# A change to a kernel

A Trainium2 kernel in raw Bass. Each change is traced through the code before it is run; then its result is given, and at the end why.

## The inputs

From the reference program:

~~~python
kernel_name = 'mk_adaln_d1_jaxref_r2_8aa7f7'
_drawn_inputs = setup_inputs
def setup_inputs(seed: int=0):
    np.random.seed(seed)
    _w = jnp.asarray
    def _L0_attn_setup():
        import jax, jax.numpy as jnp
        import numpy as np
        B, S, E, H = (2, 1024, 1024, 16)
        D = E // H
        key = jax.random.key(seed)
        ks = jax.random.split(key, 5)
        scale = 0.02
        return {'x': jax.random.normal(ks[0], (B, S, E), dtype=jnp.float32), 'Wq': jax.random.normal(ks[1], (E, E), dtype=jnp.float32) * scale, 'Wk': jax.random.normal(ks[2], (E, E), dtype=jnp.float32) * scale, 'Wv': jax.random.normal(ks[3], (E, E), dtype=jnp.float32) * scale, 'Wo': jax.random.normal(ks[4], (E, E), dtype=jnp.float32) * scale, 'bo': jnp.zeros((E,), dtype=jnp.float32)}
    _L0_attn_in = _L0_attn_setup()
    def _L0_ffn_setup():
        import jax, jax.numpy as jnp
        import numpy as np
        K = 2
        SCALING = 16.0 / 16.0
        key = jax.random.key(seed)
        ks = jax.random.split(key, 7)
        B, T, D, O, E, R = (2, 2048, 1024, 1024, 8, 16)
        return {'x': jax.random.normal(ks[0], (B, T, D), dtype=jnp.float32), 'W': jax.random.normal(ks[1], (O, D), dtype=jnp.float32) * (1.0 / np.sqrt(D)), 'b': jax.random.normal(ks[2], (O,), dtype=jnp.float32) * 0.02, 'lora_A': jax.random.normal(ks[3], (E, R, D), dtype=jnp.float32) * (1.0 / np.sqrt(D)), 'lora_B': jax.random.normal(ks[4], (E, O, R), dtype=jnp.float32) * 0.02, 'gate_w': jax.random.normal(ks[5], (E, D), dtype=jnp.float32) * 0.02, 'gate_b': jax.random.normal(ks[6], (E,), dtype=jnp.float32) * 0.02}
    _L0_ffn_in = _L0_ffn_setup()
    _L0_c = _w((lambda *s: np.random.randn(*s).astype(np.float32) * 0.05)(4, 1024))
    _L0_wmod = _w((lambda *s: np.random.randn(*s).astype(np.float32) * 0.05)(1024, 6 * 1024) * 1024 ** (-0.5))
    _d = {'L0_attn_x': _L0_attn_in['x'], 'L0_attn_Wq': _L0_attn_in['Wq'], 'L0_attn_Wk': _L0_attn_in['Wk'], 'L0_attn_Wv': _L0_attn_in['Wv'], 'L0_attn_Wo': _L0_attn_in['Wo'], 'L0_attn_bo': _L0_attn_in['bo'], 'L0_ffn_W': _L0_ffn_in['W'], 'L0_ffn_b': _L0_ffn_in['b'], 'L0_ffn_lora_A': _L0_ffn_in['lora_A'], 'L0_ffn_lora_B': _L0_ffn_in['lora_B'], 'L0_ffn_gate_w': _L0_ffn_in['gate_w'], 'L0_ffn_gate_b': _L0_ffn_in['gate_b'], 'L0_c': _L0_c, 'L0_wmod': _L0_wmod}
    _x0 = _d['L0_attn_x']
    _d['L0_attn_x'] = jax.random.normal(jax.random.fold_in(jax.random.key(seed), 1), (4, 1024, 1024), dtype=_x0.dtype)
    del _x0
    return _d
def setup_inputs(seed=0):
    import zlib
    import numpy as np
    out = dict(_drawn_inputs(seed))
    spreads = {'L0_attn_bo': (0.0, 1.046)}
    factors = {'L0_attn_Wq': 8.0,
     'L0_attn_Wk': 8.0,
     'L0_attn_Wv': 5.798,
     'L0_attn_Wo': 5.807,
     'L0_ffn_b': 37.982,
     'L0_ffn_lora_A': 4.06,
     'L0_ffn_lora_B': 4.047,
     'L0_ffn_gate_w': 4.643,
     'L0_ffn_gate_b': 43.445}
    for name, (base, spread) in spreads.items():
        noise = np.random.default_rng([zlib.crc32(name.encode()), seed]).standard_normal(out[name].shape)
        drawn = base * np.exp(spread * noise) if base else spread * noise
        out[name] = jnp.asarray(drawn.astype(out[name].dtype))
    for name, factor in factors.items():
        out[name] = (out[name] * factor).astype(out[name].dtype)
    return out
~~~

## The kernel

This version passes the check below. Parts that the changes do not touch are left out, as marked.

~~~python
from contextlib import ExitStack
import concourse.bass as bass
from concourse import mybir
F32 = mybir.dt.float32
F32R = mybir.dt.float32r
BF16 = mybir.dt.bfloat16
I32 = mybir.dt.int32
U32 = mybir.dt.uint32
ALU = mybir.AluOpType
ACT = mybir.ActivationFunctionType
AX = mybir.AxisListType
P = 128
B, S, E = 4, 1024, 1024
H = 16
D = E // H
KT = E // P
TT = S // P
PAIRS = H // 2
NE, R = 8, 16
NAG = NE * R + NE
HALF = 512
EPS = 1e-5
QSCALE = D ** -0.5
MASKED = -3.0e38
RSQRT_MAGIC = 0x5F3759DF
NEWTON = 4
EARLY, LATE = (0, 1, 3, 4), (2, 5)
UNITS = 2 * TT
def unit_chunks(u):
    t = u % TT
    return [(k0, min(4, t + 1 - k0)) for k0 in range(0, t + 1, 4)]
CHUNK0 = [sum(len(unit_chunks(v)) for v in range(u)) for u in range(UNITS + 1)]
CHUNKS = CHUNK0[UNITS]
GROUPS = UNITS // 2
ZUNITS = 6
ZMM = KT * 3
SLOTS = UNITS + 3
LN_CHUNKS = 2 * KT
STAT_CHUNKS = 2 * TT
LATE_W = 2 * P
LATE_N = len(LATE) * E // LATE_W
LATE_RING = 4
LATE_SPLIT = {slot: n for n, slot in enumerate((3, 4, 5, 6, 8, 9, 11, 12))}
LATE_MM = {slot + 2: n for slot, n in LATE_SPLIT.items()}
WO_PLAN = {slot: k for k, slot in enumerate((7, 10, 13, 14, 15, 16, 17, 18))}
LN_FIRST, LN_END = 7, 15
PLAIN = [(0,(8,8,8)),(3,(8,8,8)),(6,(8,8,8)),(9,(7,7,10)),(12,(7,8,9)),(15,(9,8,7))]
ALONE = [(SLOTS + i, (24,)) for i in range(ZUNITS)]
AFTER_NORM = [(15, (12, 12)), (17, (12, 12))] + [(SLOTS + i, (24,)) for i in range(4)]
def parts_of(plan, slot):
    return [(unit, sum(counts[:slot - first]), sum(counts[:slot - first + 1]))
            for unit, (first, counts) in enumerate(plan) if 0 <= slot - first < len(counts)]
def second_bank(plan, unit):
    return plan[unit][0] >= SLOTS and unit % 2 == 0
def slots_of(plan):
    return max(SLOTS, plan[-1][0] + len(plan[-1][1]))
def slot_of(plan, unit):
    return plan[unit][0] + len(plan[unit][1]) - 1
assert all(sum(counts) == ZMM for plan in (PLAIN, ALONE, AFTER_NORM) for _, counts in plan)
def norm_statistics(eng, step, tiles, st, dm, mean, rstd, v, half_v, t):
    sums = mean
    spread = sums.rearrange("p (t o) -> p t o", o=1).broadcast_to([P, tiles, 4])
    step(eng.tensor_reduce(sums, st[:, :, :, 1], AX.X, ALU.add))
    step(eng.scalar_tensor_tensor(out=dm, in0=spread, scalar=0.25, in1=st[:, :, :, 1],
                                  op0=ALU.mult, op1=ALU.subtract))
    eng.tensor_scalar(mean, sums, 0.25, None, ALU.mult)
    step(eng.tensor_tensor(dm, dm, dm, ALU.mult))
# ... lines 68 to 73 left out
    for _ in range(NEWTON):
        if tiles == 1:
            step(eng.scalar_tensor_tensor(out=t, in0=rstd, scalar=half_v, in1=rstd, op0=ALU.mult, op1=ALU.mult))
        else:
            step(eng.tensor_tensor(t, rstd, rstd, ALU.mult))
            step(eng.tensor_tensor(t, t, half_v, ALU.mult))
        step(eng.scalar_tensor_tensor(out=rstd, in0=t, scalar=1.5, in1=rstd, op0=ALU.subtract, op1=ALU.mult))
def stat_steps(tiles):
    return 8 + (2 if tiles == 1 else 3) * NEWTON
def modulate(pe, out, c_split, w_hi, w_lo):
    for k in range(KT):
        pe.matmul(out, c_split[:, k, :], w_hi[:, k, :], start=k == 0, stop=False)
        last = pe.matmul(out, c_split[:, k, :], w_lo[:, k, :], start=False, stop=k == KT - 1)
    return last
def sum_transposed(pe, out, rows, select):
    for tile in range(rows.shape[1] // P):
        last = pe.matmul(out[:, tile, :], rows[:, tile * P:(tile + 1) * P], select, start=True, stop=True)
    return last
def modulation_weights(wmod, vector, part, width):
    c0 = vector * E + part * width
    return wmod[:, c0:c0 + width].rearrange("(k p) n -> p k n", p=P)
def modulation_phase(nc, x, cT, wmod, c_split, select, mod_cols, identf, xn, ring_at):
    CH = 2 * len(EARLY)
    RING = 4
    with ExitStack() as ctx:
        def sb(name, shape, dt=F32):
            return ctx.enter_context(nc.sbuf_tensor(name, shape, dt))
        def sem(name):
            return ctx.enter_context(nc.semaphore(name))
# ... lines 103 to 111 left out
        psR = ctx.enter_context(nc.psum_tensor("psR", [P, 2, HALF], F32))
        psM = ctx.enter_context(nc.psum_tensor("psM", [P, len(EARLY), KT, B], F32))
# ... lines 114 to 124 left out
        def _(sp):
            sp.dma_start(c_in[:, :, :], cT).then_inc(c_loaded, 16)
            for half in range(2):
                sp.dma_start(xn[:, 4 * half:4 * half + 4, :],
                             x.rearrange("b (t p) e -> b p t e", p=P)[0][:, 4 * half:4 * half + 4, :]
                             ).then_inc(x_loaded[half], 16)
            for n in range(CH):
                if n >= RING:
                    sp.wait_ge(chunk_done, n - RING + 1)
                sp.dma_start(w_in[:, n % RING, :, :], modulation_weights(wmod, EARLY[n // 2], n % 2, HALF)
                             ).then_inc(w_loaded[n % RING], 16)
        def split_lo(eng, n):
            eng.wait_ge(w_hi_done, n + 1)
            eng.tensor_tensor(out=w_lo[:, n % RING, :, :], in0=w_in[:, n % RING, :, :],
                              in1=w_hi[:, n % RING, :, :].bitcast(F32), op=ALU.subtract).then_inc(w_lo_done[n % 2], 1)
        @block.gpsimd
        def _(pool):
            pool.memset(identf[:, :], 0.0).then_inc(ident_zeroed, 1)
            pool.wait_ge(ident_zeroed, 1)
            pool.affine_select(out=identf[:, :], in_=identf[:, :], compare_op=ALU.not_equal, fill=1.0,
                               base=0, pattern=[[-1, P]], channel_multiplier=1).then_inc(ident_ready, 1)
            pool.wait_ge(ident_ready, 1)
            pool.tensor_tensor(out=select[:, 0:B], in0=identf[0:2 * B, 0:B], in1=identf[0:2 * B, B:2 * B], op=ALU.add
                               ).then_inc(select_ready, 1)
            for n in range(0, CH, 2):
                split_lo(pool, n)
# ... lines 151 to 182 left out
        def _(dve):
            chain = [0]
            def step(ins):
                chain[0] += 1
                ins.then_inc(dve_chain, 1)
                dve.wait_ge(dve_chain, chain[0])
# ... lines 189 to 205 left out
            for t in range(TT):
                dve.tensor_scalar(xn[:, t, :], xn[:, t, :], mean[:, t:t + 1], rstd[:, t:t + 1],
                                  ALU.subtract, ALU.mult).then_inc(all_written, 1)
            for n in range(1, CH, 2):
                split_lo(dve, n)
# ... lines 211 to 215 left out
def attention_phase(nc, x, wqkv, wmod, c_split, select, mod_cols, identf, gate_rows, ctxT, wo, Wo, wo_at, arena_at, xn, nb=B):
    with ExitStack() as ctx:
        def sb(name, shape, dt=F32):
            return ctx.enter_context(nc.sbuf_tensor(name, shape, dt))
        def sem(name):
            return ctx.enter_context(nc.semaphore(name))
        BYTES = 4 * 2 * S
# ... lines 223 to 233 left out
        W = [sb("W_hi", [P, 3, KT, P], F32R), sb("W_lo", [P, 3, KT, P], F32R)]
# ... lines 235 to 238 left out
        PT = [[sb(f"PT_{part}{g}", [P, 6 + 2 * g, 2 * P], F32R) for part in ("hi", "lo")] for g in range(2)]
# ... lines 240 to 256 left out
        def psum(name, shape):
            return ctx.enter_context(nc.psum_tensor(name, shape, F32))
# ... lines 259 to 284 left out
        def wait_norm_lo(eng, b, n):
            if isinstance(b, int):
                eng.wait_ge(ln0_lo[0], (n + 1) // 2)
                if n > 1:
                    eng.wait_ge(ln0_lo[1], n // 2)
            else:
                eng.wait_ge(lnlo_done, b * LN_CHUNKS + (n - LN_CHUNKS))
        def val(hk, per, n):
            h, k = hk
            return h * (2 * per) + (k * per + max(n, 0))
        def nxt(hk):
            return (hk[0], hk[1] + 1)
        def prev(hk):
            return (hk[0], hk[1] - 1)
# ... lines 299 to 301 left out
            def batch(b, last):
                with eng.Fori(0, 3) as c:
                    h = eng.snap(4 * b + c)
                    step((h, 0), (h, 1), 2 * c + 2, True)
                    step((h, 1), (h, 2), 2 * c + 3, True)
                h = 4 * b + 3
                step((h, 0), (h, 1), 0, not last, stats=None if last else b + 1)
                if last:
                    step((h, 1), None, None, False)
                else:
                    step((h, 1), (4 * b + 4, 0), 1, True, norm=b + 1)
# ... lines 313 to 318 left out
        def _(sp):
            def load_w(hk, pair, part):
                n = 3 * hk[1] + part
                if not (isinstance(hk[0], int) and val(hk, 3, part) < 2):
                    sp.wait_ge(w_ready, val(hk, 3, part - 1) if part else val(prev(hk), 3, 2))
                sp.dma_start(W_in[:, n % 2, :, :], wqkv[bass.ds(pair, 1), part, :, :, :] if not isinstance(pair, int)
                             else wqkv[pair:pair + 1, part, :, :, :]).then_inc(w_in[n % 2], 16)
            def load_x(b):
                xt = x.rearrange("b (t p) e -> b p t e", p=P)
                sp.wait_ge(ctx_done, b * (PAIRS * GROUPS) - GROUPS)
                for half in range(2):
                    sp.dma_start(xn[:, 4 * half:4 * half + 4, :],
                                 xt[bass.ds(b, 1)].rearrange("o p t e -> (o p) t e")[:, 4 * half:4 * half + 4, :]
                                 ).then_inc(x_in[half], 16)
            def load_wo(k):
                sp.dma_start(Wo_in[:, k:k + 2, :], wo[:, k:k + 2, :]).then_inc(wo_in[k // 2], 16)
# ... lines 335 to 373 left out
        def late_split_lo(eng, n):
            eng.wait_ge(late_hi, n + 1)
            i = n % LATE_RING
            eng.tensor_tensor(out=l_lo[i][:, :, :], in0=l_in[i][:, :, :], in1=l_hi[i][:, :, :].bitcast(F32),
                              op=ALU.subtract).then_inc(late_lo[n % 2], 1)
        def norm_lo(eng, b, n, bufs, signal):
            half, k = n // KT, n % KT
            c = slice(half * HALF, (half + 1) * HALF)
            eng.wait_ge(lnhi_done, b * LN_CHUNKS + n + 1)
            eng.tensor_tensor(out=hT[1][:, k, c], in0=bufs[n % len(bufs)][:, :], in1=hT[0][:, k, c].bitcast(F32),
                              op=ALU.subtract).then_inc(signal, 1)
        @block.gpsimd
        def _(pool):
# ... lines 387 to 394 left out
            def split_w(hk, part):
                n = 3 * hk[1] + part
                pool.wait_ge(w_in[n % 2], hk[0] * 48 + 16 * (n // 2 + 1))
                if not (isinstance(hk[0], int) and hk == (0, 0)):
                    pool.wait_ge(z_done, val(prev(hk), ZUNITS, 2 * part + 2))
                pool.tensor_tensor(out=W[0][:, part, :, :], in0=W_in[:, n % 2, :, :],
                                   in1=one[:, 0:1].rearrange("p (a b) -> p a b", a=1).broadcast_to([P, KT, P]),
                                   op=ALU.mult).then_inc(whi_done, 1)
                pool.wait_ge(whi_done, val(hk, 3, part + 1))
                pool.tensor_tensor(out=W[1][:, part, :, :], in0=W_in[:, n % 2, :, :],
                                   in1=W[0][:, part, :, :].bitcast(F32), op=ALU.subtract).then_inc(w_ready, 1)
            def layer_norm(b):
                split_w((0, 0), 0)
                for n in range(0, LN_CHUNKS, 2):
                    norm_lo(pool, b, n, hn0, ln0_lo[0])
                split_w((0, 0), 1)
                split_w((0, 0), 2)
            def step(att, proj, wnext, prefetch, stats=None, norm=None):
# ... lines 413 to 418 left out
                if proj is None:
                    for j in range(SLOTS):
                        if j in LATE_SPLIT and LATE_SPLIT[j] % 2 == 0:
                            late_split_lo(pool, LATE_SPLIT[j])
                        if j in WO_PLAN:
                            k = WO_PLAN[j]
                            pool.wait_ge(wo_hi, k + 1)
                            pool.tensor_tensor(out=Wo_lo[:, k, :], in0=Wo_in[:, k, :],
                                               in1=Wo_hi[:, k, :].bitcast(F32), op=ALU.subtract).then_inc(wo_lo, 1)
                    pool.wait_ge(wo_lo, KT)
            run(pool, layer_norm, step)
# ... lines 430 to 450 left out
            def transposes(att, u):
                pe.wait_ge(norm_done, val(att, UNITS, u + 1))
                for n, (k0, nk) in enumerate(unit_chunks(u), CHUNK0[u]):
                    if n >= 2:
                        pe.wait_ge(ptlo_done, val(att, CHUNKS, n - 1))
                    for i in range(nk):
                        last = pe.transpose(psT[n % 2][:, i * P:(i + 1) * P],
                                            Pb[:, u % 2, (k0 + i) * P:(k0 + i + 1) * P], identf[:, :])
                    last.then_inc(tp_done, 1)
# ... lines 460 to 490 left out
            def v_transposes(proj, half, ctx_seen):
                pe.wait_ge(zs_done, val(proj, ZUNITS, 5 + half))
                if ctx_seen is not None:
                    pe.wait_ge(ctx_done, ctx_seen)
                pe.wait_ge(vlo_done, val(proj, 2, half))
                for i in range(4):
                    last = pe.transpose(psPV[:, i * P:(i + 1) * P], Zs[:, i * P:(i + 1) * P], identf[:, :])
                last.then_inc(vt_done, 1)
            def norm_chunk(b, n, banks):
                half, k = n // KT, n % KT
                if n % KT == 0 and not isinstance(b, int):
                    pe.wait_ge(xnorm_done, b * TT + (4 * half + 4 - TT))
                if not isinstance(b, int) or b * LN_CHUNKS + n + 1 > len(banks):
                    pe.wait_ge(lnaff_done, b * LN_CHUNKS + n - len(banks) + 1)
                for i in range(4):
                    last = pe.transpose(banks[n % len(banks)][:, i * P:(i + 1) * P],
                                        xn[:, 4 * half + i, k * P:(k + 1) * P], identf[:, :])
                last.then_inc(lnt_done, 1)
            def layer_norm(b):
                for n in range(LN_CHUNKS):
                    norm_chunk(b, n, psT)
# ... lines 512 to 542 left out
            def late_products(n):
                if n == 0:
                    pe.wait_ge(zs_done, ZUNITS * nb * PAIRS)
                else:
                    pe.wait_ge(late_rows, n)
                pe.wait_ge(late_lo[n % 2], n // 2 + 1)
                i = n % LATE_RING
                modulate(pe, psZ[0:2 * B, 0:LATE_W], c_split, l_hi[i], l_lo[i]).then_inc(late_done, 1)
            def late_columns(n):
                pe.wait_ge(late_rows, n + 1)
                tiles = LATE_W // P
                sum_transposed(pe, late_gates[:, n * tiles:(n + 1) * tiles, :], g_mod[:, :], select[:, 0:B]
                               ).then_inc(late_cols, 1)
# ... lines 556 to 561 left out
        def _(act):
            def pt_hi(att, u):
                g = u // 2
                hi = PT[g % 2][0]
                for n, (k0, nk) in enumerate(unit_chunks(u), CHUNK0[u]):
                    act.wait_ge(tp_done, val(att, CHUNKS, n + 1))
                    if g >= 2:
                        act.wait_ge(pv_done, val(att, GROUPS, g - 1))
                    q = (u % 2) * P
                    act.activation(hi[:, k0:k0 + nk, q:q + P],
                                   psT[n % 2][:, 0:nk * P].rearrange("p (k q) -> p k q", q=P), ACT.Copy
                                   ).then_inc(pthi_done, 1)
            def exps(att, u):
                n = (u % TT + 1) * P
                act.wait_ge(max_done, val(att, UNITS, u + 1))
                if u >= 2:
                    act.wait_ge(tp_done, val(att, CHUNKS, CHUNK0[u - 1]))
                act.activation(Pb[:, u % 2, 0:n], psS[u % 2][:, 0:n], ACT.Exp, bias=negmax[:, u:u + 1],
                               accum_out=rowsum[:, u:u + 1]).then_inc(exp_done, 1)
            def context_lo(att, g):
                act.wait_ge(pv_done, val(att, GROUPS, g + 1))
                if g:
                    act.wait_ge(ctx_done, val(att, GROUPS, g))
                act.activation(ctx_lo[:, :], psPV[D:P, 0:2 * P], ACT.Copy).then_inc(ctxlo_done, 1)
            def copy_z(proj, unit, norm, plan):
                act.wait_ge(z_done, val(proj, ZUNITS, unit + 1))
                if unit == 0:
                    act.wait_ge(vt_done, val(proj, 2, 0))
                    if norm is not None:
                        wait_norm_lo(act, norm, LN_CHUNKS)
                elif unit == 5:
                    act.wait_ge(vt_done, val(proj, 2, 1))
                else:
                    act.wait_ge(qklo_done, val(proj, 8, 2 * unit))
                act.activation(Zs[:, :], (psT[0] if second_bank(plan, unit) else psZ)[:, :], ACT.Copy).then_inc(zs_done, 1)
            def qk_hi(proj, unit):
                par, c = proj[1] % 2, slice((unit % 2) * HALF, (unit % 2 + 1) * HALF)
                dst = (Qs if unit < 2 else Ks)[par]
                act.wait_ge(zs_done, val(proj, ZUNITS, unit + 1))
                for head in range(2):
                    rows = slice(head * D, (head + 1) * D)
                    act.activation(dst[rows, head, c], Zs[rows, :], ACT.Copy, scale=QSCALE if unit < 2 else 1.0
                                   ).then_inc(qkhi_done, 1)
            def v_hi(proj, half):
                act.wait_ge(vt_done, val(proj, 2, half + 1))
                act.activation(Vs[proj[1] % 2][:, :, 4 * half:4 * half + 4, 0:D],
                               psPV[:, :].rearrange("p (t h d) -> p h t d", h=2, d=D), ACT.Copy
                               ).then_inc(vhi_done, 1)
            def norm_affine(b, n, banks, bufs):
                k = n % KT
                act.wait_ge(lnt_done, b * LN_CHUNKS + n + 1)
                if n >= len(bufs):
                    wait_norm_lo(act, b, n + 1 - len(bufs))
                act.activation(bufs[n % len(bufs)][:, :], banks[n % len(banks)][:, :], ACT.Identity,
                               bias=modb[:, 0, k:k + 1], scale=modb[:, 1, k:k + 1]).then_inc(lnaff_done, 1)
            def layer_norm(b):
                act.wait_ge(modb_done, b + 1)
                for n in range(LN_CHUNKS):
                    norm_affine(b, n, psT, hn0)
            def load_chunk(b, n):
                if n:
                    act.wait_ge(xc_used, b * STAT_CHUNKS + n - STAT_CHUNKS)
                src = x.rearrange("b (t p) e -> b t p e", p=P)
                src = src[b:b + 1] if isinstance(b, int) else src[bass.ds(b, 1)]
                act.dma_start(hn[1][:, :], src[:, n // 2, :, (n % 2) * HALF:(n % 2 + 1) * HALF]
                              .rearrange("o p e -> (o p) e")).then_inc(xc_in, 16)
# ... lines 628 to 677 left out
        def _(dve):
            def row_max(att, u):
                dve.wait_ge(scores_done, val(att, UNITS, u + 1))
                dve.tensor_reduce(negmax[:, u:u + 1], psS[u % 2][:, 0:(u % TT + 1) * P], AX.X, ALU.max,
                                  negate=True).then_inc(max_done, 1)
            def invert(att, u):
                dve.wait_ge(exp_done, val(att, UNITS, u + 1))
                dve.reciprocal(rinv[:, u:u + 1], rowsum[:, u:u + 1]).then_inc(rinv_done, 1)
            def normalize(att, u):
                n = (u % TT + 1) * P
                dve.wait_ge(rinv_done, val(att, UNITS, u + 1))
                dve.tensor_scalar(Pb[:, u % 2, 0:n], Pb[:, u % 2, 0:n], rinv[:, u:u + 1], None, ALU.mult
                                  ).then_inc(norm_done, 1)
            def pt_lo(att, u):
                hi, lo = PT[(u // 2) % 2]
                for n, (k0, nk) in enumerate(unit_chunks(u), CHUNK0[u]):
                    dve.wait_ge(pthi_done, val(att, CHUNKS, n + 1))
                    q = (u % 2) * P
                    dve.tensor_tensor(lo[:, k0:k0 + nk, q:q + P],
                                      psT[n % 2][:, 0:nk * P].rearrange("p (k q) -> p k q", q=P),
                                      hi[:, k0:k0 + nk, q:q + P].bitcast(F32), ALU.subtract
                                      ).then_inc(ptlo_done, 1)
            def context_sum(att, g):
                head, gg = g // 4, g % 4
                dve.wait_ge(ctxlo_done, val(att, GROUPS, g + 1))
                if g == 0:
                    dve.wait_ge(ctx_out, val(att, 16, 16))
                dve.tensor_tensor(ctxs[head * D:(head + 1) * D, gg * 2 * P:(gg + 1) * 2 * P],
                                  psPV[0:D, 0:2 * P], ctx_lo[:, :], ALU.add).then_inc(ctx_done, 1)
# ... lines 707 to 720 left out
            def v_lo(proj, half):
                v = Vs[proj[1] % 2][:, :, 4 * half:4 * half + 4, :]
                dve.wait_ge(vhi_done, val(proj, 2, half + 1))
                dve.tensor_tensor(v[:, :, :, D:2 * D], psPV[:, :].rearrange("p (t h d) -> p h t d", h=2, d=D),
                                  v[:, :, :, 0:D].bitcast(F32), ALU.subtract).then_inc(vlo_done, 1)
            def norm_chain(b):
                count = [0]
                def chain(ins):
                    count[0] += 1
                    ins.then_inc(st_done, 1)
                    dve.wait_ge(st_done, b * stat_steps(TT) + (count[0] - stat_steps(TT)))
                return chain
            def piece_statistics(b, n):
                dve.wait_ge(xc_in, b * (16 * STAT_CHUNKS) + 16 * (n + 1 - STAT_CHUNKS))
                ins = dve.bn_stats(st[:, n // 2, 2 * (n % 2):2 * (n % 2) + 2, :].rearrange("p a c -> p (a c)"),
                                   hn[1][:, :])
                ins.then_inc(xc_used, 1)
            def statistics(b, chain):
                norm_statistics(dve, chain, TT, st[:, :, :, :], dm[:, :, :], mean[:, :], rstd[:, :],
                                var[:, :], hvar[:, :], rtmp[:, :])
            def columns(b):
                bs = slice(b, b + 1) if isinstance(b, int) else bass.ds(b, 1)
                dve.tensor_copy(modb[:, :, :], mod_cols[:, 0:2, :, bs].rearrange("p v k o -> p v (k o)")
                                ).then_inc(modb_done, 1)
            def normalize_x(b, t):
                if t % 4 == 0:
                    dve.wait_ge(x_in[t // 4], b * 16)
                dve.tensor_scalar(xn[:, t, :], xn[:, t, :], mean[:, t:t + 1], rstd[:, t:t + 1],
                                  ALU.subtract, ALU.mult).then_inc(xnorm_done, 1)
            def norm_hi(b, n, bufs):
                half, k = n // KT, n % KT
                dve.wait_ge(lnaff_done, b * LN_CHUNKS + n + 1)
                dve.tensor_copy(hT[0][:, k, half * HALF:(half + 1) * HALF],
                                bufs[n % len(bufs)][:, :]).then_inc(lnhi_done, 1)
            def layer_norm(b):
                columns(b)
                for n in range(LN_CHUNKS):
                    norm_hi(b, n, hn0)
                    if n % 2:
                        norm_lo(dve, b, n, hn0, ln0_lo[1])
# ... lines 761 to 813 left out
            dve.scalar_tensor_tensor(out=g_abs[:, :, :, :], in0=g_sign[:, :, :, :], scalar=1.0, in1=g_abs[:, :, :, :],
                                     op0=ALU.subtract, op1=ALU.mult).then_inc(gate_chain, 1)
def feed_forward_phase(nc, x, ctxT, gate_rows, mod_cols, identf, Wo, w, lb, bo, bw, gate_b, out, nb=B):
    tiles = nb * TT
    with ExitStack() as ctx:
        def sb(name, shape, dt=F32):
            return ctx.enter_context(nc.sbuf_tensor(name, shape, dt))
        def sem(name):
            return ctx.enter_context(nc.semaphore(name))
        def split_pair(name, shape):
            hi = sb(name + "_hi", shape, F32R)
            at = nc.sbuf_base
            sb(name + "_bytes", shape)
            lo = nc.alloc_sbuf_tensor_at(name + "_lo", shape, F32R, offset=at)
            return hi, lo, nc.alloc_sbuf_tensor_at(name + "_in", shape, F32, offset=at)
        Wo_hi, Wo_lo, _ = Wo
        Ww_hi, Ww_lo, Ww_in = split_pair("Ww", [P, KT, E + NAG])
        LB_hi, LB_lo, LB_in = split_pair("LB", [P, E])
        ctx_in = sb("ctx_in", [P, 2, KT, P])
        c_hi, c_lo = sb("c_hi", [P, KT, P], F32R), sb("c_lo", [P, KT, P], F32R)
# ... lines 834 to 841 left out
        xaT_hi, xaT_lo = sb("xaT_hi", [P, P], F32R), sb("xaT_lo", [P, P], F32R)
        iota_i, iota = sb("iota_i", [P, NE], I32), sb("iota", [P, NE])
        logits, top, topi, topf = sb("logits", [P, NE]), sb("top", [P, 8]), sb("topi", [P, 8], U32), sb("topf", [P, 8])
        first, gates = sb("first", [P, NE]), sb("gates", [P, NE])
# ... lines 846 to 849 left out
        def psum(name, shape):
            return ctx.enter_context(nc.psum_tensor(name, shape, F32))
# ... lines 852 to 854 left out
        FC = [(0, 388), (388, 776), (776, E + NAG)]
        psA = psF[:, 2 * HALF + E - FC[2][0]:2 * HALF + FC[2][1] - FC[2][0]]
        ww_in = [sem(f"ww_in{i}") for i in range(4)]
        lb_in, rows_in = sem("lb_in"), sem("rows_in")
        ww_hi, ww_ready = sem("ww_hi"), sem("ww_ready")
        iota_done, iota_ready = sem("iota_done"), sem("iota_ready")
        c_in, x_in = [sem("c_in0"), sem("c_in1")], [sem("xt_in0"), sem("xt_in1")]
        out_done = [sem("out_done0"), sem("out_done1")]
        ga_in, gb_in = sem("ga_in"), sem("gb_in")
        chi_done, clo_done, o_done, po_free, x1_done = (
            sem("chi_done"), sem("clo_done"), sem("o_done"), sem("po_free"), sem("x1_done"))
        x1_chain, xn_done, xt_done, aff_done, h2hi_done, h2lo_done, modb_done = (
            sem("x1_chain"), sem("xn2_done"), sem("xt_done"), sem("aff_done"), sem("h2hi_done"),
# ... lines 868 to 875 left out
        def val(t, per, n):
            m, k = t
            return m * (2 * per) + (k * per + n)
        def uses(t, per=16):
            m, k = t
            return m * per + (k // 2 + 1) * per
        def add(t, n):
            return (t[0], t[1] + n)
        def number(t):
            return t[0] * 2 + t[1]
        def run(eng, head, body, tail):
            head()
            def batch(b, last):
                with eng.Fori(0, 3) as c:
                    m = eng.snap(4 * b + c)
                    body((m, 0), b, b)
                    body((m, 1), b, b)
                m = 4 * b + 3
                body((m, 0), b, b)
                if last:
                    tail((m, 1), b)
                else:
                    body((m, 1), b, b + 1)
            if nb > 1:
                with eng.Fori(0, nb - 1) as b:
                    batch(b, False)
            batch(nb - 1, True)
        def weight_lo(eng, k):
            eng.wait_ge(ww_hi, k + 1)
            eng.tensor_tensor(out=Ww_lo[:, k, :], in0=Ww_in[:, k, :], in1=Ww_hi[:, k, :].bitcast(F32),
                              op=ALU.subtract).then_inc(ww_ready, 1)
        def new_batch(t, b, b2):
            return b2 is not b
        @block.sync
        def _(sp):
            xf = x.rearrange("b (t p) e -> (b t) p e", p=P)
            of = out.rearrange("b (t p) e -> (b t) p e", p=P)
            def load_ctx(t, b, tile):
                c = ctxT.rearrange("(b k) p t -> b p k t", k=KT)
                c = c[b] if isinstance(b, int) else c[bass.ds(b, 1)].rearrange("o p k t -> (o p) k t")
                src = c[:, :, tile * P:(tile + 1) * P] if isinstance(tile, int) else c[:, :, bass.ds(tile * P, P)]
                sp.dma_start(ctx_in[:, t[1] % 2, :, :], src).then_inc(c_in[t[1] % 2], 16)
            def load_x(t):
                n = number(t)
                src = xf[n] if isinstance(n, int) else xf[bass.ds(n, 1)].rearrange("o p e -> (o p) e")
                sp.dma_start(xt[:, t[1] % 2, :], src).then_inc(x_in[t[1] % 2], 16)
            def load_gate(b, which, dst, s):
                src = gate_rows[which, :, b:b + 1, :] if isinstance(b, int) else gate_rows[which, :, bass.ds(b, 1), :]
                sp.dma_start(dst[:, :].rearrange("p (t e) -> p t e", e=P),
                             src.rearrange("t o p -> o t p").broadcast_to([P, KT, P])).then_inc(s, 16)
            load_ctx((0, 0), 0, 0)
            for i in range(2):
                sp.dma_start(Ww_in[:, 2 * i:2 * i + 2, :], w[:, 2 * i:2 * i + 2, :]).then_inc(ww_in[i], 16)
            for dst, src in ((bo_b, bo), (bw_b, bw)):
                sp.dma_start(dst[:, :], src.broadcast_to([P, E])).then_inc(rows_in, 16)
            sp.dma_start(gate_bb[:, :], gate_b.broadcast_to([P, NE])).then_inc(rows_in, 16)
            load_x((0, 0))
            load_gate(0, 0, ga, ga_in)
            load_gate(0, 1, gb, gb_in)
            for i in range(2, 4):
                sp.dma_start(Ww_in[:, 2 * i:2 * i + 2, :], w[:, 2 * i:2 * i + 2, :]).then_inc(ww_in[i], 16)
            sp.dma_start(LB_in[:, :], lb).then_inc(lb_in, 16)
            load_ctx((0, 1), 0, 1)
            load_x((0, 1))
            def store(t):
                sp.wait_ge(y_done, val(t, 1, 2))
                n = number(t)
                dst = of[n] if isinstance(n, int) else of[bass.ds(n, 1)].rearrange("o p e -> (o p) e")
                sp.dma_start(dst, xt[:, t[1] % 2, :]).then_inc(out_done[t[1] % 2], 16)
            def body(t, b, b2, ahead=None):
                b3, tile = ahead
                if b3 is not None:
                    sp.wait_ge(clo_done, val(t, 1, 1))
                    load_ctx(add(t, 2), b3, tile)
                if ahead_gate(t, b, b2, ahead):
                    sp.wait_ge(x1_done, val(t, 1, 1))
                    load_gate(b + 1, 0, ga, ga_in)
                store(t)
                if new_batch(t, b, b2):
                    sp.wait_ge(yb_done, val(t, 1, 1))
                    load_gate(b2, 1, gb, gb_in)
                if b3 is not None:
                    sp.wait_ge(out_done[t[1] % 2], uses(t))
                    load_x(add(t, 2))
            def ahead_gate(t, b, b2, ahead):
                return new_batch(t, b, b2)
            def batch(b, last):
                with sp.Fori(0, 3) as c:
                    m = sp.snap(4 * b + c)
                    body((m, 0), b, b, (b, 2 * c + 2))
                    body((m, 1), b, b, (b, 2 * c + 3))
                m = 4 * b + 3
                body((m, 0), b, b, (None, 0) if last else (b + 1, 0))
                if last:
                    store((m, 1))
                else:
                    body((m, 1), b, b + 1, (b + 1, 1))
            if nb > 1:
                with sp.Fori(0, nb - 1) as b:
                    batch(b, False)
            batch(nb - 1, True)
            for par in range(2):
                sp.wait_ge(out_done[par], 16 * (tiles // 2))
        @block.gpsimd
        def _(pool):
            pool.iota(iota_i[:, :], pattern=[[1, NE]], base=0, channel_multiplier=0).then_inc(iota_done, 1)
            def context_lo(t):
                pool.wait_ge(chi_done, val(t, 1, 1))
                pool.tensor_tensor(out=c_lo[:, :, :], in0=ctx_in[:, t[1] % 2, :, :],
                                   in1=c_hi[:, :, :].bitcast(F32), op=ALU.subtract).then_inc(clo_done, 1)
            def residual(t):
                pool.wait_ge(yb_done, val(t, 1, 1))
                pool.tensor_tensor(out=xt[:, t[1] % 2, :], in0=xt[:, t[1] % 2, :], in1=yb[:, :], op=ALU.add
                                   ).then_inc(y_done, 1)
            def head():
                context_lo((0, 0))
                for k in range(1, KT, 2):
                    weight_lo(pool, k)
                context_lo((0, 1))
            def body(t, b, b2):
                if not (isinstance(t[0], int) and number(t) + 2 >= tiles):
                    context_lo(add(t, 2))
                residual(t)
            pool.memset(yb[:, :], 0.0).then_inc(y_done, 1)
            run(pool, head, body, lambda t, b: residual(t))
        @block.tensor
        def _(pe):
            def output_projection(t, ks, first, last_k):
                if first:
                    pe.wait_ge(clo_done, val(t, 1, 1))
                    if not (isinstance(t[0], int) and number(t) == 0):
                        pe.wait_ge(po_free, val(t, 1, 0))
                for k in ks:
                    for a, wv in ((c_hi, Wo_hi), (c_hi, Wo_lo), (c_lo, Wo_hi)):
                        for half in range(2):
                            c = slice(half * HALF, (half + 1) * HALF)
                            last = pe.matmul(psO[:, c], a[:, k, :], wv[:, k, c],
                                             start=k == 0 and a is c_hi and wv is Wo_hi,
                                             stop=k == KT - 1 and a is c_lo)
                if last_k:
                    last.then_inc(o_done, 1)
            def norm_transposes(t):
                pe.wait_ge(xn_done, val(t, 1, 1))
                for k in range(KT):
                    last = pe.transpose(psH[:, k // 4, k % 4, :], xn2[:, k * P:(k + 1) * P], identf[:, :])
                    if k % 4 == 3:
                        last.then_inc(xt_done, 1)
            def feed_forward(t):
                pe.wait_ge(ww_ready, KT + 1)
                pe.wait_ge(h2lo_done, val(t, 1, 1))
                def base(g, k):
                    c0, c1 = FC[g]
                    o = psF[:, g * HALF:g * HALF + c1 - c0]
                    pe.matmul(o, h2_hi[:, k, :], Ww_hi[:, k, c0:c1], start=k == 0, stop=False)
                    pe.matmul(o, h2_hi[:, k, :], Ww_lo[:, k, c0:c1], start=False, stop=False)
                    return pe.matmul(o, h2_lo[:, k, :], Ww_hi[:, k, c0:c1], start=False,
                                     stop=g == 2 and k == KT - 1)
# ... lines 1033 to 1043 left out
                for g in range(3):
# ... lines 1045 to 1047 left out
                    pe.matmul(o, xaT_hi[:, :], LB_lo[:, c0:c1], start=False, stop=False)
                    last = pe.matmul(o, xaT_lo[:, :], LB_hi[:, c0:c1], start=False, stop=True)
                last.then_inc(f_done, 1)
            def head():
                output_projection((0, 0), range(KT), True, True)
            def body(t, b, b2):
                output_projection(add(t, 1), range(2), True, False)
                norm_transposes(t)
                output_projection(add(t, 1), range(2, KT), False, True)
                feed_forward(t)
            def tail(t, b):
                norm_transposes(t)
                feed_forward(t)
            run(pe, head, body, tail)
        @block.scalar
        def _(act):
            def context_hi(t):
                act.wait_ge(c_in[t[1] % 2], uses(t))
                act.wait_ge(o_done, val(t, 1, 0))
                act.activation(c_hi[:, :, :], ctx_in[:, t[1] % 2, :, :], ACT.Copy).then_inc(chi_done, 1)
            def norm_hi(t):
                act.wait_ge(modb_done, val(t, 1, 1))
                for k in range(KT):
                    if k % 4 == 0:
                        act.wait_ge(xt_done, val(t, 2, k // 4 + 1))
                    last = act.activation(h2n[:, k, :], psH[:, k // 4, k % 4, :], ACT.Identity,
                                          bias=modb[:, 0, k:k + 1], scale=modb[:, 1, k:k + 1])
                    if k % 4 == 3:
                        last.then_inc(aff_done, 1)
                act.wait_ge(aff_done, val(t, 2, 2))
                act.activation(h2_hi[:, :, :], h2n[:, :, :], ACT.Copy).then_inc(h2hi_done, 1)
            def gate_exp(t):
                act.wait_ge(gap_done, val(t, 1, 1))
                act.activation(e2[:, :], gap[:, :], ACT.Exp).then_inc(e2_done, 1)
            def xa_hi(t):
                act.wait_ge(xat_done, val(t, 1, 1))
                act.activation(xaT_hi[:, :], psX[:, 0:P], ACT.Copy).then_inc(xathi_done, 1)
            def head():
                context_hi((0, 0))
                for k in range(KT):
                    act.wait_ge(ww_in[k // 2], 16)
                    act.activation(Ww_hi[:, k, :], Ww_in[:, k, :], ACT.Copy).then_inc(ww_hi, 1)
                act.wait_ge(lb_in, 16)
                act.activation(LB_hi[:, :], LB_in[:, :], ACT.Copy).then_inc(ww_hi, 1)
                context_hi((0, 1))
            def body(t, b, b2):
                norm_hi(t)
                if not (isinstance(t[0], int) and number(t) + 2 >= tiles):
                    context_hi(add(t, 2))
                gate_exp(t)
                xa_hi(t)
            def tail(t, b):
                norm_hi(t)
                gate_exp(t)
                xa_hi(t)
            run(act, head, body, tail)
        @block.vector
        def _(dve):
            X_STEPS = 1 + stat_steps(1)
            G_STEPS = 10
            def norm_chain(t, before=0):
                count = [before]
                def chain(ins):
                    count[0] += 1
                    ins.then_inc(x1_chain, 1)
                    dve.wait_ge(x1_chain, val(t, X_STEPS, count[0]))
                return chain
            def residual(t, b, starts):
                chain = norm_chain(t)
                bs = slice(b, b + 1) if isinstance(b, int) else bass.ds(b, 1)
                dve.tensor_copy(modb[:, :, :], mod_cols[:, 2:4, :, bs].rearrange("p v k o -> p v (k o)")
                                ).then_inc(modb_done, 1)
                dve.wait_ge(o_done, val(t, 1, 1))
                if starts:
                    dve.wait_ge(ga_in, b * 16 + 16)
                dve.tensor_tensor(xn2[:, :], psO[:, :], bo_b[:, :], ALU.add).then_inc(po_free, 1)
                dve.wait_ge(po_free, val(t, 1, 1))
                chain(dve.tensor_tensor(xn2[:, :], xn2[:, :], ga[:, :], ALU.mult))
                dve.wait_ge(x_in[t[1] % 2], uses(t))
                x1 = xt[:, t[1] % 2, :]
                dve.tensor_tensor(x1, x1, xn2[:, :], ALU.add).then_inc(x1_done, 1)
                dve.wait_ge(x1_done, val(t, 1, 1))
                for half in range(2):
                    last = dve.bn_stats(st[:, 0, 2 * half:2 * half + 2, :].rearrange("p a c -> p (a c)"),
                                        x1[:, half * HALF:(half + 1) * HALF])
                last.then_inc(bn_done, 1)
            def statistics(t):
                chain = norm_chain(t, 1)
                dve.wait_ge(bn_done, val(t, 1, 1))
                norm_statistics(dve, chain, 1, st[:, :, :, :], dm[:, :, :], mean[:, :], rstd[:, :],
                                var[:, :], hvar[:, :], rtmp[:, :])
            def normalize(t):
                dve.tensor_scalar(xn2[:, :], xt[:, t[1] % 2, :], mean[:, 0:1], rstd[:, 0:1],
                                  ALU.subtract, ALU.mult).then_inc(xn_done, 1)
            def gating(t):
                count = [0]
                def chain(ins):
                    count[0] += 1
                    ins.then_inc(gate_chain, 1)
                    dve.wait_ge(gate_chain, val(t, G_STEPS, count[0]))
# ... lines 1148 to 1150 left out
                chain(dve.max(out=top[:, :], in_=logits[:, :]))
                dve.tensor_tensor(gap[:, :], top[:, 1:2], top[:, 0:1], ALU.subtract).then_inc(gap_done, 1)
                chain(dve.max_index(out=topi[:, :], in_max=top[:, :], in_values=logits[:, :]))
                chain(dve.tensor_copy(topf[:, :], topi[:, :]))
# ... lines 1155 to 1157 left out
                chain(dve.tensor_tensor(g2[:, :], e2[:, :], g1[:, :], ALU.mult))
                chain(dve.tensor_scalar(first[:, :], iota[:, :], topf[:, 0:1], g1[:, :], ALU.is_equal, ALU.mult))
                chain(dve.tensor_scalar(gates[:, :], iota[:, :], topf[:, 1:2], g2[:, :], ALU.is_equal, ALU.mult))
                chain(dve.tensor_tensor(gates[:, :], gates[:, :], first[:, :], ALU.add))
                assert count[0] == G_STEPS
# ... lines 1163 to 1167 left out
            def xa_lo(t):
                dve.wait_ge(xathi_done, val(t, 1, 1))
                dve.tensor_tensor(xaT_lo[:, :], psX[:, 0:P], xaT_hi[:, :].bitcast(F32), ALU.subtract
                                  ).then_inc(xatlo_done, 1)
            def output(t, b, starts):
                dve.wait_ge(f_done, val(t, 1, 1))
                dve.wait_ge(y_done, val(t, 1, 1))
                w2, c2 = FC[0][1], FC[2][0]
                dve.tensor_tensor(yb[:, 0:c2].rearrange("p (g c) -> p g c", c=w2),
                                  psF[:, 0:2 * HALF].rearrange("p (g c) -> p g c", c=HALF)[:, :, 0:w2],
                                  bw_b[:, 0:c2].rearrange("p (g c) -> p g c", c=w2), ALU.add)
                dve.tensor_tensor(yb[:, c2:E], psX[:, 0:E - c2], bw_b[:, c2:E], ALU.add).then_inc(px_free, 1)
                dve.wait_ge(px_free, val(t, 1, 1))
                dve.tensor_tensor(yb[:, c2:E], yb[:, c2:E], psF[:, 2 * HALF:2 * HALF + E - c2], ALU.add
                                  ).then_inc(pf_free, 1)
                if starts:
                    dve.wait_ge(gb_in, b * 16 + 16)
                dve.wait_ge(pf_free, val(t, 1, 1))
                dve.tensor_tensor(yb[:, :], yb[:, :], gb[:, :], ALU.mult).then_inc(yb_done, 1)
            def norm_lo(t):
                dve.wait_ge(h2hi_done, val(t, 1, 1))
                dve.tensor_tensor(h2_lo[:, :, :], h2n[:, :, :], h2_hi[:, :, :].bitcast(F32), ALU.subtract
                                  ).then_inc(h2lo_done, 1)
            def head():
                for k in range(0, KT, 2):
                    weight_lo(dve, k)
                dve.wait_ge(ww_hi, KT + 1)
                dve.tensor_tensor(LB_lo[:, :], LB_in[:, :], LB_hi[:, :].bitcast(F32), ALU.subtract
                                  ).then_inc(ww_ready, 1)
                dve.wait_ge(iota_done, 1)
                dve.tensor_copy(iota[:, :], iota_i[:, :]).then_inc(iota_ready, 1)
                dve.wait_ge(iota_ready, 1)
                dve.wait_ge(rows_in, 48)
                residual((0, 0), 0, True)
                statistics((0, 0))
                normalize((0, 0))
            def body(t, b, b2):
                norm_lo(t)
                residual(add(t, 1), b2, new_batch(t, b, b2))
                gating(t)
                statistics(add(t, 1))
                normalize(add(t, 1))
                xa_lo(t)
                output(t, b, True)
            def tail(t, b):
                norm_lo(t)
                gating(t)
                xa_lo(t)
                output(t, b, True)
            run(dve, head, body, tail)
def program(nc, x, cT, wmod, wqkv, wo, w, lb, bo, bw, gate_b, out, nb=B):
    gate_rows = nc.dram_tensor("gate_rows", [2, KT, B, P], F32, kind="Internal").ap()
    ctxT = nc.dram_tensor("ctxT", [nb * PAIRS, P, S], F32, kind="Internal").ap()
    with ExitStack() as ctx:
        identf = ctx.enter_context(nc.sbuf_tensor("identf", [P, P], F32))
        mod_cols = ctx.enter_context(nc.sbuf_tensor("mod_cols", [P, 4, KT, B], F32))
        wo_at = nc.sbuf_base
        ctx.enter_context(nc.sbuf_tensor("Wo_bytes", [P, 2, KT, E], F32))
# ... lines 1226 to 1228 left out
        with nc.sbuf_tensor("pair_arena", [P, 2 * 4 * 2 * S], F32), \
                nc.sbuf_tensor("c_split", [P, KT, 2 * B], F32R) as c_split, \
                nc.sbuf_tensor("select", [2 * B, 2 * B], F32) as select:
# ... lines 1232 to 1236 left out
def kernel(L0_attn_x, L0_attn_Wq, L0_attn_Wk, L0_attn_Wv, L0_attn_Wo, L0_attn_bo, L0_ffn_W, L0_ffn_b,
# ... lines 1238 to 1241 left out
    def features_by_partition(a):
        return np.ascontiguousarray(a.T.reshape(KT, P, a.shape[0]).transpose(1, 0, 2))
    def by_pair(a):
        return a.T.reshape(KT, P, PAIRS, P).transpose(2, 1, 0, 3)
# ... lines 1246 to 1259 left out
    args = [nc.dram_tensor(f"in_{n}", a.shape, F32, kind="ExternalInput").ap() for n, a in arrays.items()]
    out = nc.dram_tensor("out", (B, S, E), F32, kind="ExternalOutput").ap()
# ... lines 1262 to 1265 left out
~~~

## The check

Each version is built for the chip and then run in the instruction-level simulator with its race detector on. The run must end, and the outputs must be finite and agree with the reference within bounds. A version can fail by a data race, a semaphore race, a deadlock, NaN or inf, wrong values, a read of memory that it has not written, or a refusal by the build. The simulator fills memory that was never written with NaN and refuses most reads of bytes that still belong to an earlier tile.

## Change 1, to the kernel above

~~~diff
--- before.py
+++ after.py
@@ -40,9 +40,9 @@
 LATE_W = 2 * P
 LATE_N = len(LATE) * E // LATE_W
 LATE_RING = 4
-LATE_SPLIT = {slot: n for n, slot in enumerate((3, 4, 5, 6, 8, 9, 11, 12))}
+LATE_SPLIT = {slot: n for n, slot in enumerate((5, 6, 7, 8, 9, 10, 12, 13))}
 LATE_MM = {slot + 2: n for slot, n in LATE_SPLIT.items()}
-WO_PLAN = {slot: k for k, slot in enumerate((7, 10, 13, 14, 15, 16, 17, 18))}
+WO_PLAN = {slot: k for k, slot in enumerate((8, 11, 13, 14, 15, 16, 17, 18))}
 LN_FIRST, LN_END = 7, 15
 PLAIN = [(0,(8,8,8)),(3,(8,8,8)),(6,(8,8,8)),(9,(7,7,10)),(12,(7,8,9)),(15,(9,8,7))]
 ALONE = [(SLOTS + i, (24,)) for i in range(ZUNITS)]
@@ -923,20 +923,22 @@
                 src = gate_rows[which, :, b:b + 1, :] if isinstance(b, int) else gate_rows[which, :, bass.ds(b, 1), :]
                 sp.dma_start(dst[:, :].rearrange("p (t e) -> p t e", e=P),
                              src.rearrange("t o p -> o t p").broadcast_to([P, KT, P])).then_inc(s, 16)
+            def load_w(i):
+                sp.dma_start(Ww_in[:, 2 * i:2 * i + 2, :], w[:, 2 * i:2 * i + 2, :]).then_inc(ww_in[i], 16)
             load_ctx((0, 0), 0, 0)
-            for i in range(2):
-                sp.dma_start(Ww_in[:, 2 * i:2 * i + 2, :], w[:, 2 * i:2 * i + 2, :]).then_inc(ww_in[i], 16)
+            load_x((0, 0))
             for dst, src in ((bo_b, bo), (bw_b, bw)):
                 sp.dma_start(dst[:, :], src.broadcast_to([P, E])).then_inc(rows_in, 16)
             sp.dma_start(gate_bb[:, :], gate_b.broadcast_to([P, NE])).then_inc(rows_in, 16)
-            load_x((0, 0))
             load_gate(0, 0, ga, ga_in)
+            load_w(0)
+            load_ctx((0, 1), 0, 1)
+            load_w(1)
+            load_x((0, 1))
             load_gate(0, 1, gb, gb_in)
-            for i in range(2, 4):
-                sp.dma_start(Ww_in[:, 2 * i:2 * i + 2, :], w[:, 2 * i:2 * i + 2, :]).then_inc(ww_in[i], 16)
+            load_w(2)
+            load_w(3)
             sp.dma_start(LB_in[:, :], lb).then_inc(lb_in, 16)
-            load_ctx((0, 1), 0, 1)
-            load_x((0, 1))
             def store(t):
                 sp.wait_ge(y_done, val(t, 1, 2))
                 n = number(t)
@@ -988,10 +990,11 @@
                 pool.tensor_tensor(out=xt[:, t[1] % 2, :], in0=xt[:, t[1] % 2, :], in1=yb[:, :], op=ALU.add
                                    ).then_inc(y_done, 1)
             def head():
-                context_lo((0, 0))
-                for k in range(1, KT, 2):
-                    weight_lo(pool, k)
+                weight_lo(pool, 1)
+                weight_lo(pool, 3)
                 context_lo((0, 1))
+                weight_lo(pool, 5)
+                weight_lo(pool, 7)
             def body(t, b, b2):
                 if not (isinstance(t[0], int) and number(t) + 2 >= tiles):
                     context_lo(add(t, 2))
@@ -1085,11 +1088,12 @@
             def head():
                 context_hi((0, 0))
                 for k in range(KT):
+                    if k == KT // 2:
+                        context_hi((0, 1))
                     act.wait_ge(ww_in[k // 2], 16)
                     act.activation(Ww_hi[:, k, :], Ww_in[:, k, :], ACT.Copy).then_inc(ww_hi, 1)
                 act.wait_ge(lb_in, 16)
                 act.activation(LB_hi[:, :], LB_in[:, :], ACT.Copy).then_inc(ww_hi, 1)
-                context_hi((0, 1))
             def body(t, b, b2):
                 norm_hi(t)
                 if not (isinstance(t[0], int) and number(t) + 2 >= tiles):
@@ -1189,18 +1193,22 @@
                 dve.tensor_tensor(h2_lo[:, :, :], h2n[:, :, :], h2_hi[:, :, :].bitcast(F32), ALU.subtract
                                   ).then_inc(h2lo_done, 1)
             def head():
-                for k in range(0, KT, 2):
+                dve.wait_ge(chi_done, 1)
+                dve.tensor_tensor(c_lo[:, :, :], ctx_in[:, 0, :, :], c_hi[:, :, :].bitcast(F32), ALU.subtract
+                                  ).then_inc(clo_done, 1)
+                dve.wait_ge(iota_done, 1)
+                dve.tensor_copy(iota[:, :], iota_i[:, :]).then_inc(iota_ready, 1)
+                dve.wait_ge(iota_ready, 1)
+                weight_lo(dve, 0)
+                dve.wait_ge(rows_in, 48)
+                residual((0, 0), 0, True)
+                statistics((0, 0))
+                normalize((0, 0))
+                for k in range(2, KT, 2):
                     weight_lo(dve, k)
                 dve.wait_ge(ww_hi, KT + 1)
                 dve.tensor_tensor(LB_lo[:, :], LB_in[:, :], LB_hi[:, :].bitcast(F32), ALU.subtract
                                   ).then_inc(ww_ready, 1)
-                dve.wait_ge(iota_done, 1)
-                dve.tensor_copy(iota[:, :], iota_i[:, :]).then_inc(iota_ready, 1)
-                dve.wait_ge(iota_ready, 1)
-                dve.wait_ge(rows_in, 48)
-                residual((0, 0), 0, True)
-                statistics((0, 0))
-                normalize((0, 0))
             def body(t, b, b2):
                 norm_lo(t)
                 residual(add(t, 1), b2, new_batch(t, b, b2))
~~~

### Trace

1. The hunks in order.
 - Constants: `LATE_SPLIT` slots become 5,6,7,8,9,10,12,13. `LATE_MM` follows as 7,8,9,10,11,12,14,15. `WO_PLAN` becomes 8,11,13..18. Touches late_hi/late_lo/late_done, wo_hi/wo_lo, the late ring and psZ.
 - SP head of feed_forward: load order only, with `load_w(i)` as a new helper. Touches ctx_in, xt, bo_b, bw_b, gate_bb, ga, gb, Ww_in, LB_in.
 - Pool head: `context_lo((0, 0))` is removed, and `context_lo((0, 1))` sits between weights 3 and 5.
 - Act head: `context_hi((0, 1))` moves before k=4.
 - DVE head: it makes c_lo for tile 0, and the iota copy, residual, statistics and normalize move ahead of weights 2,4,6 and LB.

2. Does the slot table reorder late work against Wo work? Old order: L0..L3, W0 (7), L4, L5, W1 (10), L6, L7, W2 (13). New order: L0..L3 at 5..8, W0 at 8, L4 at 9, L5 at 10, W1 at 11, L6 at 12, L7 at 13, W2 at 13. Two slots now hold both kinds. On Pool the printed loop tests `if j in LATE_SPLIT` before `if j in WO_PLAN`, so Pool's sequence is unchanged. Slot 8 holds n=3 and slot 13 holds n=7, both odd, so Pool runs only Wo there. All slots stay below SLOTS = 16+3 = 19, and LATE_MM ends at 15.

3. Can the four-deep ring close a cycle? L4 reuses ring 0 after product 0: slot 9 against PE slot 7. L5 is 10 against 8, L6 is 12 against 9, and L7 is 13 against 10. Each producer slot comes after the product it needs, and product n waits `late_lo[n % 2]` from two slots earlier. In the printed functions Pool and DVE wait on late_hi, and PE waits on late_lo and late_rows. The step bodies on SP, PE, Act and DVE that place the loads, late_rows and columns are left out. The printed lines show no backward edge, since every late event moves later with the relative order kept.

4. Do the reordered SP loads break a count? No wait stands in the head before or after the edit. c_in[0], c_in[1], x_in[0], x_in[1], ga_in, gb_in and ww_in[0..3] get one DMA each. rows_in gets three, and its head wait is `wait_ge(rows_in, 48)`, the full total, so completion order does not matter. The slices in `load_w(i)` are the old ones, covering k = 2i and 2i+1. The helper reads `w` and `ww_in` from the enclosing function. These close.

5. Who now supplies clo_done = 1? DVE: `dve.wait_ge(chi_done, 1)`, subtract into c_lo, inc clo_done. Act's `context_hi((0, 0))` waits c_in[0] at 16 and o_done at 0, then chi_done = 1. The DVE read of ctx_in[:, 0] follows Act's wait transitively. Operands: in0 [P,KT,P] fp32 SBUF, in1 c_hi bitcast to F32, out F32R SBUF. All start at partition 0, so the two SBUF inputs share a start quadrant, as the Trainium skill's Vector page asks. `weight_lo` on DVE has the same form of operands.

6. Two engines now increment clo_done. Can Pool's increment satisfy PE's `>= 1`? Pool's `context_lo((0, 1))` waits chi_done >= val((0,1),1,1) = 2. Act's second chi increment follows `act.wait_ge(o_done, val(t, 1, 0))` = 1. o_done 1 comes from PE's head, which waited clo_done >= 1. So the order is DVE inc, PE wait, o_done, Act, chi 2, Pool inc. The first two increments are in one chain, and later ones are Pool's alone. No ambiguous wait.

7. Same chain for the bytes. c_hi: Act's rewrite for tile 1 could meet DVE's read of tile 0, but o_done >= 1 implies clo_done >= 1, which fires on completion of that DVE read. c_lo: Pool's write for tile 1 follows PE's last tile-0 matmul, hence DVE's write too. ctx_in slot 0: SP's body at (0,0) waits `clo_done` 1 before `load_ctx(add(t, 2), ...)`, so both Act's and DVE's reads are finished. c_in[0]'s second DMA therefore also follows Act's wait for 16.

8. Deadlock in the heads? Act: chi 1; weights 0..3 on ww_in[0] and ww_in[1]; `context_hi((0, 1))` needs c_in[1] = uses = (0+1)*16 = 16, issued unconditionally, and o_done 1. PE's head needs clo_done 1, which DVE gives as its first act. DVE then waits iota_done 1, which Pool's first instruction gives. Pool: weight_lo 1 needs ww_hi 2 and weight_lo 3 needs ww_hi 4, both before Act's context_hi. Then chi 2, clo 2, then ww_hi 6 and 8. No engine waits on something placed behind its own wait.

9. DVE continues: weight_lo(0) needs ww_hi 1; rows_in 48; residual needs o_done 1, ga_in 16 and x_in[0] 16; po_free 1; statistics; xn_done 1. PE's body needs clo 2 and po_free val((0,1),1,0) = 1 before touching psO, so the DVE read of psO is separated from it. It then needs xn_done 1. Then feed_forward needs `ww_ready` KT+1 = 9. DVE gives k=0,2,4,6 plus LB = 5, and Pool gives 1,3,5,7 = 4, total 9. DVE's late weights need only ww_hi up to 9, which Act produces before its body's norm_hi. Act's head never waits on DVE's later work. Closed.

10. Is a buffer from the early DVE block overwritten by the moved code? weights 2,4,6 write Ww_lo over Ww_in, each element read and written in place as before, after ww_hi k+1. xn2 is untouched by them. The next xn2 write, in residual (0,1), waits o_done 2, whose PE completion follows `norm_transposes(t)`. modb is rewritten after `norm_lo` waited h2hi_done 1, so Act's affine has finished reading it. x1_chain counts are unchanged, since weight_lo uses other semaphores. iota is written and waited before gating.

11. Pool's body then runs `context_lo(add(t, 2))`, waiting chi 3, which follows o_done 2. c_lo reuse is ordered. y_done's initial memset increment is untouched, so output's wait at 1 and store's at 2 still count right.

12. Weighing: no fault follows from the printed lines. The riskiest new access is DVE's c_lo subtraction, sharing clo_done, c_hi and ctx_in with Pool, Act and SP. The line `act.wait_ge(o_done, val(t, 1, 0))` closes it together with PE's clo_done wait. The remaining doubt is the unprinted placement of late rows, columns and loads around the shifted slots. The forecast is a pass.

Verdict before the run: it passes the check (chance of passing: 88 in 100).

### Result

The version passed the check.

## Why change 1 passed

A near version deadlocked:

~~~text
DeadlockException: Deadlock detected!
simulate(): machine quiescent with 6 timeline(s) still parked — deadlock:
  The program has branches, so an instruction said to be still to come may never run.
  Core 0: PL is stuck at I-1175 (TensorTensor, kernel.py:426): wo_hi (Sem171) is 7 and must be >= 8. Everything found on this core that adds to it has run; ACT I-8482 (Activation, kernel.py:673) is the last in program order.
[cut]
~~~

From that version to this one (the hunks that bear on the fault; 4 others are left out):

~~~diff
--- before.py
+++ after.py
@@ -41,7 +41,7 @@
 LATE_N = len(LATE) * E // LATE_W
 LATE_RING = 4
-LATE_SPLIT = {slot: n for n, slot in enumerate((5, 6, 7, 8, 10, 11, 12, 13))}
+LATE_SPLIT = {slot: n for n, slot in enumerate((5, 6, 7, 8, 9, 10, 12, 13))}
 LATE_MM = {slot + 2: n for slot, n in LATE_SPLIT.items()}
-WO_PLAN = {slot: k for k, slot in enumerate((9, 12, 14, 15, 16, 16.5, 17, 18))}
+WO_PLAN = {slot: k for k, slot in enumerate((8, 11, 13, 14, 15, 16, 17, 18))}
 LN_FIRST, LN_END = 7, 15
 PLAIN = [(0,(8,8,8)),(3,(8,8,8)),(6,(8,8,8)),(9,(7,7,10)),(12,(7,8,9)),(15,(9,8,7))]
~~~

Pool's printed loop reads the two tables in `for j in range(SLOTS)` with tests such as `if j in WO_PLAN`, so a key counts there only if it is an integer from 0 to 18; `LATE_SPLIT` also builds `LATE_MM`, and the other engines' loops are left out. The easiest place to break is therefore `WO_PLAN`. In this version its keys are 8, 11, 13, 14, 15, 16, 17, 18: eight distinct integers, one for each k from 0 to 7.

The near version had `16.5` for k = 5. No j equals 16.5, so Pool's printed loop skips k = 5. Act's loop is left out, but the message fits the same skip there: wo_hi ends at 7, with every increment found having run. Pool at k = 7 executes `pool.wait_ge(wo_hi, k + 1)`, needs 8, and parks for ever. At k = 6 the wait for 7 could still be met by Act's seventh increment, which came from k = 7. The repaired line puts k = 5 at slot 16.

The reordered heads hold separately. `dve.wait_ge(chi_done, 1)` starts c_lo, PE's clo_done wait gates o_done, and `act.wait_ge(o_done, val(t, 1, 0))` keeps Act from rewriting c_hi before then. The ww_ready total stays 5 + 4 = 9.

On a chip. No chip run of this version is shown, and a pass in the simulator leaves that open.

The trace in hindsight. The forecast was right. Step 2 decided the table question by listing the integer slots, all below SLOTS = 19; steps 5 to 9 closed the head reordering. It did not say that a key outside `range(SLOTS)` drops an increment.

Step 3 is false in "with the relative order kept". Before, product 2 stood at slot 7 and split 4 at slot 8; now both stand at 9. Product 3 and split 5 likewise go from 8 and 9 to both at 10. The ring still closes no cycle, by its slot margins: 9 against 7, 10 against 8, 12 against 9, 13 against 10.

Step 3 also rested on left-out step bodies. The pass settles its doubt about where the late loads, rows and columns stand, as far as the simulator's check goes.

To carry over. When a change re-slots work through a dictionary tested by `if j in ...` inside an integer loop, check that every key is a distinct integer within the range. Then recount the increments against the last wait on that semaphore.
